# A change to a kernel

A Trainium2 kernel in raw Bass. Each change is traced through the code before it is run; then its result is given, and at the end why.

## The inputs

From the reference program:

~~~python
kernel_name = 'mk_perceiver_d2_seqx_r4_350da2'
~~~

The reference program's inputs, by name, type and shape:

~~~text
x: float32 [16, 64, 256]
ctx_1024: float32 [16, 1601, 256]
L0_xattn_wq: float32 [256, 256]
L0_xattn_bq: float32 [256]
L0_xattn_wk: float32 [256, 256]
L0_xattn_bk: float32 [256]
L0_xattn_wv: float32 [256, 256]
L0_xattn_bv: float32 [256]
L0_xattn_wo: float32 [256, 256]
L0_xattn_bo: float32 [256]
L0_attn_context: float32 [2, 512, 192]
L0_attn_Wq: float32 [256, 1024]
L0_attn_Wk: float32 [192, 1024]
L0_attn_Wv: float32 [192, 1024]
L0_attn_Wout: float32 [1024, 256]
L0_attn_bout: float32 [256]
L0_ffn_gate_w1: float32 [256, 256]
L0_ffn_gate_b1: float32 [256]
L0_ffn_gate_w2: float32 [8, 256]
L0_ffn_gate_b2: float32 [8]
L0_ffn_W1: float32 [1024, 256]
L0_ffn_b1: float32 [1024]
L0_ffn_W2: float32 [256, 1024]
L0_ffn_b2: float32 [256]
L0_ffn_TW1: float32 [8, 1024, 256]
L0_ffn_Tb1: float32 [8, 1024]
L0_ffn_TW2: float32 [8, 256, 1024]
L0_ffn_Tb2: float32 [8, 256]
L1_xattn_Wq: float32 [256, 256]
L1_xattn_bq: float32 [256]
L1_xattn_Wk: float32 [16, 256]
L1_xattn_bk: float32 [16]
L1_xattn_Wv: float32 [16, 256]
L1_xattn_bv: float32 [16]
L1_xattn_Wo: float32 [256, 256]
L1_xattn_bo: float32 [256]
L1_attn_Wq: float32 [256, 256]
L1_attn_bq: float32 [256]
L1_attn_Wk: float32 [256, 256]
L1_attn_bk: float32 [256]
L1_attn_Wv: float32 [256, 256]
L1_attn_bv: float32 [256]
L1_attn_Wo: float32 [256, 256]
L1_attn_bo: float32 [256]
L1_attn_slopes: float32 [16]
L1_ffn_ln1_w: float32 [256]
L1_ffn_ln2_w: float32 [256]
L1_ffn_Wq: float32 [256, 256]
L1_ffn_Wk: float32 [256, 64]
L1_ffn_Wv: float32 [256, 64]
L1_ffn_Wo: float32 [256, 256]
L1_ffn_Wr: float32 [256, 8]
L1_ffn_Wg: float32 [8, 256, 512]
L1_ffn_Wu: float32 [8, 256, 512]
L1_ffn_Wd: float32 [8, 512, 256]
~~~

## The kernel

This version passes the check below. Parts that the changes do not touch are left out, as marked.

~~~python
from contextlib import ExitStack, contextmanager
import numpy as np
import concourse.bass as bass
from concourse import mybir
F32 = mybir.dt.float32
I32 = mybir.dt.int32
ALU = mybir.AluOpType
ACT = mybir.ActivationFunctionType
AX = mybir.AxisListType.X
P = 128
BATCH, SEQ, DIM = 16, 64, 256
TOKENS = BATCH * SEQ
TILES = TOKENS // P
CHUNKS = DIM // P
BANK = 512
HALVES = TOKENS // BANK
HEADS, HEAD_DIM = 16, 16
PAIRS = HEADS // 2
GROUP_PAIRS = 4
GROUPS = 2
GROUP_HEADS = 8
KEYS = 1601
KEY_TILES = -(-KEYS // P)
KEYS_PADDED = KEY_TILES * P
LAST_KEYS = KEYS - (KEY_TILES - 1) * P
LN_EPS = 1e-5
# ... lines 27 to 29 left out
        self.nc, self.dram = nc, dram
        self.counted = []
# ... lines 32 to 35 left out
        numbers, self.counted = sorted(self.counted), []
# ... lines 37 to 42 left out
    def sbuf(self, stack, name, shape, dtype=F32):
        return stack.enter_context(self.nc.sbuf_tensor(name, shape, dtype))
    def banks(self, stack, name, n):
        return stack.enter_context(self.nc.psum_tensor(name, [P, n, BANK], F32))
    def sem(self, stack, name):
        semaphore = stack.enter_context(self.nc.semaphore(name))
        self.counted.append(semaphore.num)
        return semaphore
def norm_block(core, name, src, dst, dst_t, centered, feature_scale=None, loads=(), fills=(), again=None, bulk=None, moments_ready=False,
               tasks=(), copies=(), copies_after=0, pool_program=None, task_loads=0):
    nc = core.nc
    rounds = 1 if again is None else 2
    last_rows = dst if again is None else again
    with ExitStack() as stack:
        stats, moments = core.stats, core.moments
        units = 2
        spread = [core.sbuf(stack, f"{name}_spread{i}", [P, 3, TILES]) for i in range(rounds)]
        rstd = [core.sbuf(stack, f"{name}_rstd{i}", [P, TILES]) for i in range(rounds)]
        turned = core.banks(stack, f"{name}_turned", 4)
        loaded = core.sem(stack, f"{name}_loaded")
        tasks_loaded = core.sem(stack, f"{name}_tasks_loaded")
        sums_done = core.sem(stack, f"{name}_sums_done")
        aggregated = core.sem(stack, f"{name}_aggregated")
        own_step = core.sem(stack, f"{name}_own_step")
        spread_ready = core.sem(stack, f"{name}_spread_ready")
        root_ready = core.sem(stack, f"{name}_root_ready")
        first_rows_ready = core.sem(stack, f"{name}_first_rows_ready")
        rows_ready = core.sem(stack, f"{name}_rows_ready")
        turned_ready = core.sem(stack, f"{name}_turned_ready")
        turned_moved = core.sem(stack, f"{name}_turned_moved")
        products_ready = core.sem(stack, f"{name}_products_ready")
        moved = {on: core.sem(stack, f"{name}_moved_{on}") for on in ("dve", "act")}
        copied = core.sem(stack, f"{name}_copied")
        psum = core.banks(stack, f"{name}_psum", 2 * units) if tasks else None
        def moved_count(on, n):
            return sum(task[2] == on for task in tasks[:n])
        def unit(i):
            return psum[:, 2 * (i % units):2 * (i % units) + 2, :]
        with core.block() as block:
# ... lines 82 to 99 left out
            def _(pool):
                for tile, value in fills:
                    nc.gpsimd.memset(tile, value)
                if pool_program is not None:
                    pool.wait_ge(loaded, 16 * (len(loads) - task_loads))
                    pool_program(pool)
# ... lines 106 to 108 left out
                def step(ins):
                    steps[0] += 1
                    ins.then_inc(own_step, 1)
                    dve.wait_ge(own_step, steps[0])
                def inverse_root(i):
                    dve.wait_ge(root_ready, i + 1)
                    step(nc.vector.reciprocal(spread[i][:, 2], spread[i][:, 1]))
                    step(nc.vector.tensor_tensor(spread[i][:, 2], spread[i][:, 2], spread[i][:, 0], ALU.mult))
                    step(nc.vector.tensor_tensor(spread[i][:, 2], spread[i][:, 2], spread[i][:, 1], ALU.add))
                    step(nc.vector.tensor_scalar(spread[i][:, 2], spread[i][:, 2], 0.5, None, ALU.mult))
                    step(nc.vector.reciprocal(rstd[i][:], spread[i][:, 2]))
# ... lines 120 to 158 left out
            def _(pe):
# ... lines 160 to 170 left out
                for i, (products, _, on) in enumerate(tasks):
# ... lines 172 to 178 left out
                    last.then_inc(products_ready, 1)
            @block.scalar
            def _(act):
                for i in range(rounds):
                    act.wait_ge(spread_ready, i + 1)
                    nc.scalar.activation(spread[i][:, 1], spread[i][:, 0], ACT.Sqrt).then_inc(root_ready, 1)
                for half in range(HALVES):
                    act.wait_ge(turned_ready, half + 1)
                    for c in range(CHUNKS):
                        scale = 1.0 if feature_scale is None else feature_scale[:, c:c + 1]
                        last = nc.scalar.activation(dst_t[:, c, half * BANK:(half + 1) * BANK],
                                                    turned[:, HALVES * c + half, :], ACT.Copy if feature_scale is None else ACT.Identity,
                                                    scale=scale)
                    last.then_inc(turned_moved, 1)
                if tasks:
                    act.wait_ge(tasks_loaded, 16 * task_loads)
                for i, (_, move, on) in enumerate(tasks):
# ... lines 196 to 201 stand in the diff
    with ExitStack() as stack:
        psum = core.banks(stack, f"{name}_psum", 2 * units)
        products_ready = core.sem(stack, f"{name}_products_ready")
        moved = {on: core.sem(stack, f"{name}_moved_{on}") for on in ("dve", "act")}
        own_step = core.sem(stack, f"{name}_own_step")
        copied = core.sem(stack, f"{name}_copied")
        def moved_count(i):
            return sum(tasks[k][2] == tasks[i][2] for k in range(i + 1))
        with core.block() as block:
            @block.sync
            def _(sp):
                for tile, view in copies:
                    sp.dma_start(tile, view).then_inc(copied, 16)
                if copies:
                    sp.wait_ge(copied, 16 * len(copies))
# ... lines 217 to 219 left out
            def _(pe):
                for i, (products, _, on) in enumerate(tasks):
                    if i >= units:
                        pe.wait_ge(moved[tasks[i - units][2]], moved_count(i - units))
                    u = 2 * (i % units)
                    for part, lhs_t, rhs, start, stop, _ in products:
                        last = nc.tensor.matmul(part(psum[:, u:u + 2, :]), lhs_t, rhs, start=start, stop=stop)
                    last.then_inc(products_ready, 1)
# ... lines 228 to 230 left out
                def step(ins):
                    steps[0] += 1
                    ins.then_inc(own_step, 1)
                    dve.wait_ge(own_step, steps[0])
# ... lines 235 to 239 left out
            def _(act):
                for i, (_, move, on) in enumerate(tasks):
                    if on == "act":
                        act.wait_ge(products_ready, i + 1)
                        move(psum[:, 2 * (i % units):2 * (i % units) + 2, :], None).then_inc(moved["act"], 1)
def feature_products(weights, m, src_t, chunks=CHUNKS, rows=P, cols=P):
# ... lines 246 to 250 left out
    tasks = []
    for weights, m_tiles, src_t, dst, bias, relu in jobs:
        for m in range(m_tiles):
            def move_dve(unit, step, m=m, dst=dst, bias=bias, relu=relu):
                out = dst[:, m, :].rearrange("p (h n) -> p h n", h=HALVES)
                if bias is None:
                    return nc.vector.tensor_copy(out, unit)
                if relu:
                    return nc.vector.tensor_scalar(out, unit, bias[:, m:m + 1], 0.0, ALU.add, ALU.max)
                return nc.vector.tensor_scalar(out, unit, bias[:, m:m + 1], None, ALU.add)
            def move_act(unit, step, m=m, dst=dst, bias=bias, relu=relu):
                out = dst[:, m, :].rearrange("p (h n) -> p h n", h=HALVES)
                func = ACT.Relu if relu else (ACT.Copy if bias is None else ACT.Identity)
                return nc.scalar.activation(out, unit, func, bias=0.0 if bias is None else bias[:, m:m + 1])
# ... lines 265 to 267 left out
def add_projection(core, name, heads_t, chunks, weights, x, limit=None):
    nc = core.nc
    tasks = []
    for t in range(TILES):
        products = [(lambda u: u[:, 0, 0:DIM], heads_t[:, k, t * P:(t + 1) * P], weights[:, k, :],
                     k == 0, k == chunks - 1, 0) for k in range(chunks)]
        def move(unit, step, t=t):
            added = nc.vector.tensor_tensor(x[:, t, :], unit[:, 0, 0:DIM], x[:, t, :], ALU.add)
            if limit is None:
                step(added)
                step(nc.vector.bn_stats(core.stats[:, t, :], x[:, t, :]))
                return nc.vector.bn_aggr(core.moments[:, t, :], core.stats[:, t, :])
            step(added)
            return nc.vector.tensor_scalar(x[:, t, :], x[:, t, :], -limit, limit, ALU.max, ALU.min)
# ... lines 282 to 288 left out
PAIR_ROWS = 2 * HEAD_DIM
def cross_attention(core):
    nc, dram, x = core.nc, core.dram, core.x
# ... lines 292 to 294 left out
        def sb(stack, name, shape, dtype=F32):
            return core.sbuf(stack, f"{layer}_{name}", shape, dtype)
        wo, wk, wv = (sb(outer, n, [P, CHUNKS, DIM]) for n in ("wo", "wk", "wv"))
        w_shared, b_shared = sb(outer, "w_shared", [P, CHUNKS, PAIR_ROWS]), sb(outer, "b_shared", [P, 1])
        bk, bv = sb(outer, "bk", [P, GROUPS]), sb(outer, "bv", [P, GROUPS])
        heads_t = sb(outer, "heads_t", [P, GROUPS, TOKENS])
        bo = sb(outer, "bo", [P, DIM])
        cross_attention_block(core, layer, x, wo, wk, wv, bk, bv, bo, w_shared, b_shared, scratch, heads_t)
        add_projection(core, f"{layer}_out", heads_t, CHUNKS, wo, x)
def cross_attention_block(core, layer, x, wo, wk, wv, bk, bv, bo, w_shared, b_shared, scratch, heads_t):
    nc, dram = core.nc, core.dram
    SCALE = float(HEAD_DIM) ** -0.5
    CHUNKS_PER_GROUP = len(K_STARTS)
# ... lines 308 to 316 left out
    with ExitStack() as stack:
        def sb(name, shape, dtype=F32):
            return core.sbuf(stack, f"{layer}_{name}", shape, dtype)
        def sem(name):
            return core.sem(stack, f"{layer}_{name}")
        def sem_of_both(name):
            both.append(stack.enter_context(nc.semaphore(f"{layer}_{name}")))
# ... lines 324 to 517 left out
                def _(pool):
                    for i in range(2):
                        nc.gpsimd.memset(q_stack[i][:].bitcast(F32), 0.0).then_inc(zeros_ready, 1)
                    for i in range(2):
                        nc.gpsimd.memset(v_shared[i][:, KEY_TILES - 1, :], 0.0).then_inc(zeros_ready, 1)
                    split_parts(pool, 0)
# ... lines 524 to 558 left out
                    def step(ins):
                        steps[0] += 1
                        ins.then_inc(own_step, 1)
                        dve.wait_ge(own_step, steps[0])
# ... lines 563 to 626 left out
        turned = core.banks(stack, f"{layer}_turned", 2)
# ... lines 628 to 643 left out
        turned_ready = sem("turned_ready")
        turned_moved = sem("turned_moved")
# ... lines 646 to 870 left out
    nc, dram, x = core.nc, core.dram, core.x
    with ExitStack() as outer:
        heads_t = core.sbuf(outer, "wide_heads_t", [P, WIDE_HEADS, TOKENS])
# ... lines 874 to 884 left out
                    (tile[h][:], dram[f"L0_attn_{n}"][h]) for h in range(2) for tile, n in ((w_q, "wq"), (w_k, "wk"), (w_v, "wv"))])
# ... lines 886 to 888 left out
    nc, dram, x = core.nc, core.dram, core.x
# ... lines 890 to 894 left out
        def sb(name, shape):
            return core.sbuf(stack, f"wide_{name}", shape)
        def sem(name):
            return core.sem(stack, f"wide_{name}")
        q_t = [sb(f"q_t{i}", [P, TOKENS]) for i in range(2)]
        k_t = [sb(f"k_t{i}", [P, WIDE_KEYS]) for i in range(2)]
# ... lines 901 to 903 left out
        stats = [sb(f"stats{i}", [P, 4]) for i in range(2)]
        scores = [core.banks(stack, f"wide_scores{i}", 2) for i in range(2)]
        turned = core.banks(stack, "wide_turned", 2)
# ... lines 907 to 918 left out
        turned_ready = sem("turned_ready")
        turned_moved = sem("turned_moved")
# ... lines 921 to 938 left out
            def _(pool):
                pool.wait_ge(out_loaded, 32)
                nc.gpsimd.tensor_tensor(x[:], x[:], bout[:].unsqueeze(1).to_broadcast([P, TILES, DIM]), ALU.add)
# ... lines 942 to 970 left out
                def turn(h, t):
                    n = TILES * h + t
                    pe.wait_ge(probs_ready, n + 1)
                    if not (isinstance(h, int) and n == 0):
                        pe.wait_ge(turned_moved, n)
                    for i in range(WIDE_KEY_TILES):
                        last = nc.tensor.transpose(turned[:, i // 4, (i % 4) * P:(i % 4 + 1) * P],
                                                   probs[t % 2][:, i * P:(i + 1) * P], core.ident[:])
                    last.then_inc(turned_ready, 1)
# ... lines 980 to 1088 left out
    nc, dram, x = core.nc, core.dram, core.x
    with ExitStack() as outer:
        def sb(stack, name, shape):
            return core.sbuf(stack, f"ffn_{name}", shape)
        xn_t, gate_t = (sb(outer, n, [P, CHUNKS, TOKENS]) for n in ("xn_t", "gate_t"))
# ... lines 1094 to 1098 left out
            xn = sb(inner, "xn", [P, TILES, DIM])
# ... lines 1100 to 1106 left out
def merged_ffn_block(core, xn_t, gate_t, gate_tiles):
    nc, dram, x = core.nc, core.dram, core.x
    with ExitStack() as stack:
        def sb(name, shape):
            return core.sbuf(stack, f"ffn_{name}", shape)
        def sem(name):
            return core.sem(stack, f"ffn_{name}")
# ... lines 1114 to 1122 left out
        spread = sb("spread", [P, BATCH, SPREAD])
# ... lines 1124 to 1136 left out
        spread_ready = sem("spread_ready")
# ... lines 1138 to 1151 left out
        with core.block() as block:
# ... lines 1153 to 1299 left out
            def _(act):
                act.wait_ge(bias_1_ready, 1)
                for m in range(HIDDEN_TILES):
                    for half in range(HALVES):
                        act.wait_ge(up_done, HALVES * m + half + 1)
                        for i in range(BATCH // HALVES):
                            b = half * (BATCH // HALVES) + i
                            last = nc.scalar.activation(hidden_t[:, m, b * SEQ:(b + 1) * SEQ],
                                                        up_psum[:, half, i * SEQ:(i + 1) * SEQ], ACT.Gelu_apprx_tanh,
                                                        bias=bias_1[:, m, b:b + 1])
                        last.then_inc(hidden_ready, 1)
SPLIT_ROWS = 4 * HEAD_DIM
SHARED_BUFFERS = 3
CHUNKS_OF_KEYS = len(K_STARTS)
def shared_attention(core):
    nc, dram, x = core.nc, core.dram, core.x
    scratch = nc.dram_tensor("q_scratch", [2, CHUNKS, P, TOKENS], F32, kind="Internal").ap()
# ... lines 1317 to 1323 stand in the diff
        k = [sb(outer, f"k{i}", [P, EVEN_KEYS], F32R) for i in range(SHARED_BUFFERS)]
        q = [sb(outer, f"q{i}", [P, HEADS, SEQ], F32R) for i in range(SHARED_BUFFERS)]
        wq, bq = sb(outer, "wq", [P, CHUNKS, DIM]), sb(outer, "bq", [P, CHUNKS])
        norm_block(core, "shared_norm", x, core.hn, core.hn_t, True, moments_ready=True,
                   fills=[(t[SPLIT_ROWS:].bitcast(F32), 0.0) for t in (*k, *q)],
                   loads=[(t[:], dram[f"L1_xattn_{n}"]) for t, n in ((wq, "wq"), (wo, "wo"), (bq, "bq"), (bv, "bv"))]
# ... lines 1330 to 1336 stand in the diff
    RING_UNITS = 2 * PAIRS
    COLUMN_TILES = 4
    TILE_COLS = HEADS * SEQ // COLUMN_TILES
    BUFFERS = SHARED_BUFFERS
# ... lines 1341 to 1345 left out
    with ExitStack() as stack:
        def sb(name, shape, dtype=F32):
            return core.sbuf(stack, f"shared_{name}", shape, dtype)
        def sem(name):
            return core.sem(stack, f"shared_{name}")
# ... lines 1351 to 1356 left out
        rows = sb("rows", [P, 2, COLUMN_TILES, HEAD_DIM])
# ... lines 1358 to 1360 left out
        parts = [core.h[:].rearrange("p t n -> p (t n)").rearrange("p (c n) -> p c n", c=CHUNKS).bitcast(F32R),
                 heads_t[:].bitcast(F32R)]
# ... lines 1363 to 1374 left out
        loaded = [sem(f"loaded{i}") for i in range(BUFFERS)]
# ... lines 1376 to 1387 left out
        rows_ready = sem("rows_ready")
# ... lines 1389 to 1397 left out
        with core.block() as block:
# ... lines 1399 to 1614 left out
            def _(act):
# ... lines 1616 to 1620 left out
                def batch(b):
                    for t in range(KEY_TILES):
# ... lines 1623 to 1626 left out
                        for h in range(2):
                            act.wait_ge(scored, 2 * n + h + 1)
                            nc.scalar.activation(exps[n % 2][0:m, h * BANK:(h + 1) * BANK], scores[0:m, h, :],
                                                 ACT.Exp, scale=SCALE).then_inc(exps_done, 1)
                        if t == MAXIMA_STEP and b + 1 < BATCH:
                            move_maxima(b + 1)
                for i, (m, half) in enumerate(query_units):
                    act.wait_ge(queries_ready, i + 1)
                    nc.scalar.activation(parts[0][:, m, half * BANK:(half + 1) * BANK], ring[:, i, :], ACT.Identity,
                                         bias=bq[:, m:m + 1]).then_inc(high_ready, 1)
                act.wait_ge(v1_loaded, 16)
                nc.scalar.activation(v[:, :, 0:KEY_TILES - 1, 0:HEAD_DIM], v1[:, :, 0:KEY_TILES - 1, :], ACT.Copy)
                nc.scalar.activation(v[0:LAST_KEYS, :, KEY_TILES - 1, 0:HEAD_DIM], v1[0:LAST_KEYS, :, KEY_TILES - 1, :],
                                     ACT.Copy).then_inc(values_placed, 1)
                move_maxima(0)
                for b in range(BATCH):
                    batch(b)
def value_tasks(nc, xn_t, wv, v):
    tasks = []
# ... lines 1646 to 1663 stand in the diff
    VALUE_COLS = HEAD_DIM + 1
    TURNED_HEADS = 256
    with ExitStack() as stack:
        def sb(n, shape):
            return core.sbuf(stack, f"{name}_{n}", shape)
        def sem(n):
            return core.sem(stack, f"{name}_{n}")
# ... lines 1671 to 1677 left out
        turned = core.banks(stack, f"{name}_turned", 2)
# ... lines 1679 to 1686 left out
        turned_ready = sem("turned_ready")
        turned_moved = sem("turned_moved")
        weighed_ready = sem("weighed_ready")
        inverse_ready = sem("inverse_ready")
# ... lines 1691 to 1704 stand in the diff
                    nc.gpsimd.tensor_tensor(core.x[:], core.x[:], out_bias[:].unsqueeze(1).to_broadcast([P, TILES, DIM]), ALU.add)
# ... lines 1706 to 1711 stand in the diff
                        for i in range(2):
                            b = 2 * u + i
                            last = nc.tensor.matmul(scores[u % 2][i * SEQ:(i + 1) * SEQ, g, :].rearrange("p (j k) -> p j k", k=SEQ),
                                                    q_t[:, g, b * SEQ:(b + 1) * SEQ],
                                                    core.k_blocks[:, g, :, b * SEQ:(b + 1) * SEQ], start=True, stop=True,
                                                    skip_group_check=True)
                    last.then_inc(scored, 1)
                def turn(u):
                    for half in range(2):
                        pe.wait_ge(exp_done, 2 * u + half + 1)
                        if u > 0:
                            pe.wait_ge(turned_moved, 2 * (u - 1) + half + 1)
# ... lines 1724 to 1726 left out
                        last.then_inc(turned_ready, 1)
# ... lines 1728 to 1801 left out
            def _(act):
                def exp(u):
# ... lines 1804 to 1811 left out
                    nc.scalar.activation(probs[u % 2][:, GROUP_HEADS:], logits[u % 2][:, GROUP_HEADS:], ACT.Exp,
                                         scale=-1.0).then_inc(exp_done, 1)
                def move_turned(u):
                    for half in range(2):
                        act.wait_ge(turned_ready, 2 * u + half + 1)
                        if u > 0:
                            act.wait_ge(weighed_ready, u)
                        nc.scalar.activation(probs_t[:, half * HALF_PAIRS:(half + 1) * HALF_PAIRS, :].rearrange("p n q -> p (n q)"),
                                             turned[:, half, :], ACT.Copy).then_inc(turned_moved, 1)
                exp(0)
                for u in range(UNITS):
                    if u + 1 < UNITS:
                        exp(u + 1)
                    move_turned(u)
def alibi_attention(core):
    nc, dram, x = core.nc, core.dram, core.x
# ... lines 1828 to 1853 stand in the diff
LIMIT = 100.0
def rotary_tasks(core, name, stack, xn_t, weights, swapped, cos, sin, dst):
# ... lines 1856 to 1875 stand in the diff
    nc, dram, x, h, hn, hn_t = core.nc, core.dram, core.x, core.h, core.hn, core.hn_t
    with ExitStack() as inner:
        def sb(stack, name, shape):
            return core.sbuf(stack, f"moe_{name}", shape)
        wq, wq_swapped, wk, wk_swapped, wv = (
            sb(inner, n, [P, CHUNKS, DIM]) for n in ("wq", "wq_swapped", "wk", "wk_swapped", "wv"))
        cos, sin = sb(inner, "cos", [P, SEQ]), sb(inner, "sin", [P, SEQ])
        causal = sb(inner, "causal", [P, HEADS, SEQ])
# ... lines 1884 to 1901 stand in the diff
        w_in = core.sbuf(stack, "experts_w_in", [P, EXPERTS, 2, CHUNKS, EXPERT_HIDDEN])
        w_out = core.sbuf(stack, "experts_w_out", [P, EXPERTS, EXPERT_TILES, DIM])
        by_slot = core.sbuf(stack, "moe_by_slot", [P, 2, SLOT_TILES])
        sources, targets = (core.sbuf(stack, f"moe_{n}", [P, SLOT_TILES], I32) for n in ("sources", "targets"))
        tile_expert = core.sbuf(stack, "moe_tile_expert", [P, SLOT_TILES], I32)
        weights_loaded = stack.enter_context(nc.semaphore("experts_weights_loaded"))
        choice_block(core, w_in, w_out, weights_loaded, by_slot, sources, targets, tile_expert)
        experts_block(core, w_in, w_out, weights_loaded, by_slot[:, 1, :], sources, targets, tile_expert, out)
def choice_block(core, w_in, w_out, weights_loaded, by_slot, sources, targets, tile_expert):
    nc, dram, h, hn, hn_t, wo, router = core.nc, core.dram, core.h, core.hn, core.hn_t, core.wo, core.router
    heads_t = hn[:].rearrange("p t n -> p (t n)").rearrange("p (c n) -> p c n", c=CHUNKS)
# ... lines 1913 to 1917 left out
        def sb(name, s):
            return core.sbuf(stack, f"router_{name}", s)
        def sem(name):
            return core.sem(stack, f"router_{name}")
        stats, moments = core.stats, core.moments
        spread, rstd = sb("spread", [P, 3, TILES]), sb("rstd", [P, TILES])
# ... lines 1924 to 1937 left out
        turned = [core.banks(stack, f"router_turned{i}", 1) for i in range(2)]
# ... lines 1939 to 1941 left out
        filled = slot_psum[:, 0, 0:2 * SLOT_TILES]
# ... lines 1943 to 1952 left out
        turned_ready = sem("turned_ready")
        turned_moved = sem("turned_moved")
        logits_ready = sem("logits_ready")
        sums_done = sem("sums_done")
        moments_ready = sem("moments_ready")
        spread_ready = sem("spread_ready")
        root_ready = sem("root_ready")
        rstd_ready = sem("rstd_ready")
        rows_ready = sem("rows_ready")
# ... lines 1962 to 1968 left out
        own_step = sem("own_step")
        with core.block() as block:
            @block.sync
            def _(sp):
                sp.dma_start(ranks[:], dram["ranks"]).then_inc(ranks_loaded, 16)
                for e in range(EXPERTS):
                    if e == FIRST_EXPERTS:
                        sp.wait_ge(rows_ready, TILES)
                    sp.dma_start(w_in[:, e], dram["expert_in"][e]).then_inc(weights_loaded, 16)
                    sp.dma_start(w_out[:, e], dram["expert_out"][e]).then_inc(weights_loaded, 16)
# ... lines 1979 to 1987 left out
                def turn(t):
                    pe.wait_ge(h_ready, t + 1)
                    if t >= 2:
                        pe.wait_ge(turned_moved, t - 1)
                    for c in range(CHUNKS):
                        last = nc.tensor.transpose(turned[t % 2][:, 0, c * P:(c + 1) * P], h[:, t, c * P:(c + 1) * P], core.ident[:])
                    last.then_inc(turned_ready, 1)
# ... lines 1995 to 2038 left out
                def step(ins):
                    steps[0] += 1
                    ins.then_inc(own_step, 1)
                    dve.wait_ge(own_step, steps[0])
# ... lines 2043 to 2141 left out
def experts_block(core, w_in, w_out, weights_loaded, shares, sources, targets, tile_expert, out):
    nc, x, h = core.nc, core.x, core.h
    IN_BUFFERS, OUT_BUFFERS = 4, 3
    LAST_UNITS = TILES // 2
    with ExitStack() as stack:
        def sb(name, shape):
            return core.sbuf(stack, f"experts_{name}", shape)
        def sem(name):
            return core.sem(stack, f"experts_{name}")
        rows = [sb(f"rows{i}", [P, DIM]) for i in range(IN_BUFFERS)]
# ... lines 2152 to 2327 left out
def perceiver(nc, dram, out):
    core = Core(nc, dram)
    with ExitStack() as stack:
        core.x = core.sbuf(stack, "x", [P, TILES, DIM])
        core.ident = core.sbuf(stack, "ident", [P, P])
        core.even_head = core.sbuf(stack, "even_head", [P, 1])
        core.stats, core.moments = core.sbuf(stack, "stats", [P, TILES, 6]), core.sbuf(stack, "moments", [P, TILES, 2])
        core.odd_head = core.sbuf(stack, "odd_head", [P, 1])
        core.v1_scratch = nc.dram_tensor("v1_scratch", [BATCH, P, KEY_TILES * HEAD_DIM], F32, kind="Internal").ap()
        core.k1_scratch = nc.dram_tensor("k1_scratch", [BATCH, 2, HEAD_DIM, len(K_STARTS), BANK], F32, kind="Internal").ap()
# ... lines 2338 to 2340 left out
        core.h = core.sbuf(stack, "moe_h", [P, TILES, DIM])
        core.hn, core.hn_t = core.sbuf(stack, "moe_hn", [P, TILES, DIM]), core.sbuf(stack, "moe_hn_t", [P, CHUNKS, TOKENS])
        core.ln1 = core.sbuf(stack, "moe_ln1", [P, CHUNKS])
        core.ln2, core.router = core.sbuf(stack, "moe_ln2", [P, CHUNKS]), core.sbuf(stack, "moe_router", [P, CHUNKS, EXPERTS])
        core.order = core.sbuf(stack, "moe_order", [P, EXPERTS])
        core.wo = core.sbuf(stack, "moe_wo", [P, CHUNKS, DIM])
        core.rows = nc.dram_tensor("moe_rows", [TOKENS, DIM], F32, kind="Internal").ap()
# ... lines 2348 to 2353 stand in the diff
        moe_experts(core, out)
def chunked(w, rows=P):
    k = w.shape[0]
    return w.reshape(k // rows, rows, w.shape[1]).transpose(1, 0, 2)
def column(b):
# ... lines 2359 to 2444 left out
def kernel(**inputs):
# ... lines 2446 to 2449 left out
    dram = {k[3:]: nc.dram_tensor(k, v.shape, mybir.dt.from_np(v.dtype), kind="ExternalInput").ap()
# ... lines 2451 to 2456 left out
~~~

## The check

Each version is built for the chip and then run in the instruction-level simulator with its race detector on. The run must end, and the outputs must be finite and agree with the reference within bounds. A version can fail by a data race, a semaphore race, a deadlock, NaN or inf, wrong values, a read of memory that it has not written, or a refusal by the build. The simulator fills memory that was never written with NaN and refuses most reads of bytes that still belong to an earlier tile.

## Change 1, to the kernel above

~~~diff
--- before.py
+++ after.py
@@ -196,6 +196,185 @@
                     if on == "act":
                         act.wait_ge(products_ready, i + 1)
                         move(unit(i), None).then_inc(moved["act"], 1)
+def joint_block(core, name, heads_t, chunks, weights, dst, dst_t, feature_scale=None, again=None, loads=(), task_loads=0, fills=(),
+                tasks=(), unit_banks=1, turn_after=2, copies=(), keys_copied=None, copies_after=(), pool_program=None):
+    nc, x = core.nc, core.x
+    stats, moments = core.stats, core.moments
+    rounds = 1 if again is None else 2
+    last_rows = dst if again is None else again
+    per_half = TILES // HALVES
+    slots = 4 // unit_banks
+    with ExitStack() as stack:
+        spread = [[core.sbuf(stack, f"{name}_spread{i}{h}", [P, 3, per_half]) for h in range(HALVES)] for i in range(rounds)]
+        rstd = [[core.sbuf(stack, f"{name}_rstd{i}{h}", [P, per_half]) for h in range(HALVES)] for i in range(rounds)]
+        psum = core.banks(stack, f"{name}_psum", 4)
+        turned = core.banks(stack, f"{name}_turned", 4)
+        loaded = core.sem(stack, f"{name}_loaded")
+        tasks_loaded = core.sem(stack, f"{name}_tasks_loaded")
+        row_done = core.sem(stack, f"{name}_row_done")
+        row_added = core.sem(stack, f"{name}_row_added")
+        own_step = core.sem(stack, f"{name}_own_step")
+        spread_ready = [core.sem(stack, f"{name}_spread_ready{i}") for i in range(rounds)]
+        root_ready = [core.sem(stack, f"{name}_root_ready{i}") for i in range(rounds)]
+        rows_ready = core.sem(stack, f"{name}_rows_ready")
+        turned_ready = core.sem(stack, f"{name}_turned_ready")
+        turned_moved = core.sem(stack, f"{name}_turned_moved")
+        products_ready = core.sem(stack, f"{name}_products_ready")
+        moved = {on: core.sem(stack, f"{name}_moved_{on}") for on in ("dve", "act")}
+        def moved_count(on, n):
+            return sum(task[2] == on for task in tasks[:n])
+        def unit(i):
+            return psum[:, unit_banks * (i % slots):unit_banks * (i % slots + 1), :]
+        with core.block() as block:
+            @block.sync
+            def _(sp):
+                for i, (tile, view) in enumerate(loads):
+                    sp.dma_start(tile, view).then_inc(tasks_loaded if i < task_loads else loaded, 16)
+                for half, (half_copies, n) in enumerate(zip(copies, copies_after)):
+                    for on in ("dve", "act"):
+                        if moved_count(on, n):
+                            sp.wait_ge(moved[on], moved_count(on, n))
+                    for tile, view in half_copies:
+                        sp.dma_start(tile, view).then_inc(keys_copied[half], 16)
+                sp.wait_ge(tasks_loaded, 16 * task_loads)
+                if len(loads) > task_loads:
+                    sp.wait_ge(loaded, 16 * (len(loads) - task_loads))
+            @block.gpsimd
+            def _(pool):
+                for tile, value in fills:
+                    nc.gpsimd.memset(tile, value)
+                if pool_program is not None:
+                    pool.wait_ge(loaded, 16 * (len(loads) - task_loads))
+                    pool_program(pool)
+            @block.tensor
+            def _(pe):
+                def turn(half):
+                    for t in range(half * per_half, (half + 1) * per_half):
+                        pe.wait_ge(rows_ready, t + 1)
+                        for c in range(CHUNKS):
+                            last = nc.tensor.transpose(turned[:, HALVES * c + half, (t % per_half) * P:(t % per_half + 1) * P],
+                                                       last_rows[:, t, c * P:(c + 1) * P], core.ident[:])
+                    last.then_inc(turned_ready, 1)
+                def run_task(i):
+                    products, _, _, half = tasks[i]
+                    if i < slots:
+                        pe.wait_ge(row_added, per_half + unit_banks * (i + 1))
+                    else:
+                        on = tasks[i - slots][2]
+                        pe.wait_ge(moved[on], moved_count(on, i - slots + 1))
+                    pe.wait_ge(turned_moved, half + 1)
+                    for part, lhs_t, rhs, start, stop in products:
+                        last = nc.tensor.matmul(part(unit(i)), lhs_t, rhs, start=start, stop=stop)
+                    last.then_inc(products_ready, 1)
+                for t in range(TILES):
+                    if t >= 4:
+                        pe.wait_ge(row_added, t - 3)
+                    for k in range(chunks):
+                        last = nc.tensor.matmul(psum[:, t % 4, 0:DIM], heads_t[:, k, t * P:(t + 1) * P], weights[:, k, :],
+                                                start=k == 0, stop=k == chunks - 1)
+                    last.then_inc(row_done, 1)
+                turn(0)
+                pe.wait_ge(tasks_loaded, 16 * task_loads)
+                for i in range(turn_after):
+                    run_task(i)
+                turn(1)
+                for i in range(turn_after, len(tasks)):
+                    run_task(i)
+            @block.vector
+            def _(dve):
+                steps = [0]
+                def step(ins):
+                    steps[0] += 1
+                    ins.then_inc(own_step, 1)
+                    dve.wait_ge(own_step, steps[0])
+                def inverse_root(i, half):
+                    tile = spread[i][half]
+                    dve.sem_inc(spread_ready[i], 1)
+                    dve.wait_ge(root_ready[i], half + 1)
+                    step(nc.vector.reciprocal(tile[:, 2], tile[:, 1]))
+                    step(nc.vector.tensor_tensor(tile[:, 2], tile[:, 2], tile[:, 0], ALU.mult))
+                    step(nc.vector.tensor_tensor(tile[:, 2], tile[:, 2], tile[:, 1], ALU.add))
+                    step(nc.vector.tensor_scalar(tile[:, 2], tile[:, 2], 0.5, None, ALU.mult))
+                    step(nc.vector.reciprocal(rstd[i][half][:], tile[:, 2]))
+                for half in range(HALVES):
+                    rows = range(half * per_half, (half + 1) * per_half)
+                    variance = moments[:, half * per_half:(half + 1) * per_half, 1]
+                    for t in rows:
+                        dve.wait_ge(row_done, t + 1)
+                        nc.vector.tensor_tensor(x[:, t, :], psum[:, t % 4, 0:DIM], x[:, t, :], ALU.add).then_inc(row_added, 1)
+                        dve.wait_ge(row_added, t + 1)
+                        step(nc.vector.bn_stats(stats[:, t, :], x[:, t, :]))
+                        nc.vector.bn_aggr(moments[:, t, :], stats[:, t, :]).then_inc(own_step, 1)
+                        steps[0] += 1
+                    dve.wait_ge(own_step, steps[0])
+                    step(nc.vector.tensor_scalar(spread[0][half][:, 0], variance, LN_EPS, None, ALU.add))
+                    inverse_root(0, half)
+                    for t in rows:
+                        ins = nc.vector.tensor_scalar(dst[:, t, :], x[:, t, :], moments[:, t, 0:1],
+                                                      rstd[0][half][:, t % per_half:t % per_half + 1], ALU.subtract, ALU.mult)
+                        if again is None:
+                            ins.then_inc(rows_ready, 1)
+                        else:
+                            ins.then_inc(own_step, 1)
+                            steps[0] += 1
+                    if again is not None:
+                        step(nc.vector.tensor_tensor(spread[1][half][:, 0], variance, rstd[0][half][:], ALU.mult))
+                        step(nc.vector.tensor_tensor(spread[1][half][:, 0], spread[1][half][:, 0], rstd[0][half][:], ALU.mult))
+                        step(nc.vector.tensor_scalar(spread[1][half][:, 0], spread[1][half][:, 0], LN_EPS, None, ALU.add))
+                        inverse_root(1, half)
+                        for t in rows:
+                            nc.vector.tensor_scalar(again[:, t, :], dst[:, t, :], rstd[1][half][:, t % per_half:t % per_half + 1],
+                                                    None, ALU.mult).then_inc(rows_ready, 1)
+                dve.wait_ge(tasks_loaded, 16 * task_loads)
+                for i, (_, move, on, _) in enumerate(tasks):
+                    if on == "dve":
+                        dve.wait_ge(products_ready, i + 1)
+                        move(unit(i), step).then_inc(moved["dve"], 1)
+            @block.scalar
+            def _(act):
+                def root(i, half):
+                    act.wait_ge(spread_ready[i], half + 1)
+                    nc.scalar.activation(spread[i][half][:, 1], spread[i][half][:, 0], ACT.Sqrt).then_inc(root_ready[i], 1)
+                def move_turned(half):
+                    act.wait_ge(turned_ready, half + 1)
+                    for c in range(CHUNKS):
+                        scale = 1.0 if feature_scale is None else feature_scale[:, c:c + 1]
+                        last = nc.scalar.activation(dst_t[:, c, half * BANK:(half + 1) * BANK], turned[:, HALVES * c + half, :],
+                                                    ACT.Copy if feature_scale is None else ACT.Identity, scale=scale)
+                    last.then_inc(turned_moved, 1)
+                def run_moves(first, end):
+                    for i in range(first, end):
+                        _, move, on, _ = tasks[i]
+                        if on == "act":
+                            act.wait_ge(products_ready, i + 1)
+                            move(unit(i), None).then_inc(moved["act"], 1)
+                for i in range(rounds):
+                    root(i, 0)
+                move_turned(0)
+                for i in range(rounds):
+                    root(i, 1)
+                act.wait_ge(tasks_loaded, 16 * task_loads)
+                run_moves(0, turn_after)
+                move_turned(1)
+                run_moves(turn_after, len(tasks))
+def half_products(weights, m, src_t, half, chunks=CHUNKS):
+    return [(lambda u: u[:, 0, :], weights[:, k, m * P:(m + 1) * P], src_t[:, k, half * BANK:(half + 1) * BANK],
+             k == 0, k == chunks - 1) for k in range(chunks)]
+def half_tasks(core, weights, src_t, dst, bias, relu, half, engines):
+    nc = core.nc
+    tasks = []
+    for m in range(CHUNKS):
+        def move_dve(unit, step, m=m):
+            out = dst[:, m, half * BANK:(half + 1) * BANK]
+            if relu:
+                return nc.vector.tensor_scalar(out, unit[:, 0, :], bias[:, m:m + 1], 0.0, ALU.add, ALU.max)
+            return nc.vector.tensor_scalar(out, unit[:, 0, :], bias[:, m:m + 1], None, ALU.add)
+        def move_act(unit, step, m=m):
+            return nc.scalar.activation(dst[:, m, half * BANK:(half + 1) * BANK], unit[:, 0, :], ACT.Relu if relu else ACT.Identity,
+                                        bias=bias[:, m:m + 1])
+        on = engines[m % len(engines)]
+        tasks.append((half_products(weights, m, src_t, half), move_dve if on == "dve" else move_act, on, half))
+    return tasks
 def dense_block(core, name, tasks, copies=(), pool_program=None):
     nc = core.nc
     units = 4
@@ -1317,7 +1496,7 @@
     with ExitStack() as outer:
         def sb(stack, name, shape, dtype=F32):
             return core.sbuf(stack, f"shared_{name}", shape, dtype)
-        wo, heads_t = sb(outer, "wo", [P, CHUNKS, DIM]), sb(outer, "heads_t", [P, CHUNKS, TOKENS])
+        wo, heads_t = core.shared_wo, core.heads_t
         bv, bo = sb(outer, "bv", [P, 1]), sb(outer, "bo", [P, DIM])
         v = sb(outer, "v", [P, BATCH, KEY_TILES, 2 * HEAD_DIM])
         v1 = sb(outer, "v1", [P, BATCH, KEY_TILES, HEAD_DIM])
@@ -1330,7 +1509,6 @@
                    + [(bo[:], dram["L1_xattn_bo"].partition_broadcast(P)), (core.ln1[:], dram["L1_ffn_ln1"]),
                       (core.ln2[:], dram["L1_ffn_ln2"])])
         shared_attention_block(core, k, q, wq, bq, v, v1, bv, bo, scratch, heads_t)
-        add_projection(core, "shared_out", heads_t, CHUNKS, wo, x)
 def shared_attention_block(core, k, q, wq, bq, v, v1, bv, bo, scratch, heads_t):
     nc = core.nc
     SCALE = float(HEAD_DIM) ** -0.5
@@ -1646,18 +1824,20 @@
     per_unit = 4
     for b0 in range(0, BATCH, per_unit):
         products = [(lambda u, i=i, e=e: u[e * SEQ:(e + 1) * SEQ, 0, i * P:(i + 1) * P],
-                     xn_t[:, k, (b0 + i) * SEQ:(b0 + i + 1) * SEQ], wv[:, k, e * P:(e + 1) * P], k == 0, k == CHUNKS - 1, b0 * HALVES // BATCH)
+                     xn_t[:, k, (b0 + i) * SEQ:(b0 + i + 1) * SEQ], wv[:, k, e * P:(e + 1) * P], k == 0, k == CHUNKS - 1)
                     for i in range(per_unit) for k in range(CHUNKS) for e in range(2)]
         def move(unit, step, b0=b0):
             return nc.scalar.activation(v[:, b0:b0 + per_unit, :, 0:HEAD_DIM].rearrange("p b n d -> p (b n) d"),
                                         unit[:, 0, :].rearrange("p (n d) -> p n d", d=HEAD_DIM), ACT.Copy)
-        tasks.append((products, move, "act"))
+        tasks.append((products, move, "act", b0 * HALVES // BATCH))
     return tasks
 def key_block_copies(core, k_t):
-    return [(core.k_blocks[j * HEAD_DIM:(j + 1) * HEAD_DIM, :, j, :], k_t[j * HEAD_DIM:(j + 1) * HEAD_DIM, :, :])
-            for j in range(GROUP_HEADS)]
-def self_attention_block(core, name, q_t, v, bias, bv, heads_t, fills=(), out_bias=None):
+    return [[(core.k_blocks[j * HEAD_DIM:(j + 1) * HEAD_DIM, :, j, half * BANK:(half + 1) * BANK],
+              k_t[j * HEAD_DIM:(j + 1) * HEAD_DIM, :, half * BANK:(half + 1) * BANK]) for j in range(GROUP_HEADS)]
+            for half in range(HALVES)]
+def self_attention_block(core, name, q_t, v, bias, bv, heads_t, keys_copied, out_bias=None):
     nc = core.nc
+    core.counted += [copied.num for copied in keys_copied]
     SCALE = float(HEAD_DIM) ** -0.5
     UNITS = BATCH // 2
     HALF_PAIRS = PAIRS // 2
@@ -1691,14 +1871,11 @@
         mixed_ready = sem("mixed_ready")
         heads_turned_ready = sem("heads_turned_ready")
         heads_ready = sem("heads_ready")
-        filled = sem("filled")
         with core.block() as block:
             @block.sync
             def _(sp):
-                for tile, view in fills:
-                    sp.dma_start(tile, view).then_inc(filled, 16)
-                if fills:
-                    sp.wait_ge(filled, 16 * len(fills))
+                for copied in keys_copied:
+                    sp.wait_ge(copied, 16 * GROUP_HEADS)
             @block.gpsimd
             def _(pool):
                 if out_bias is not None:
@@ -1706,6 +1883,7 @@
             @block.tensor
             def _(pe):
                 def score(u):
+                    pe.wait_ge(keys_copied[u * HALVES // UNITS], 16 * GROUP_HEADS)
                     if u >= 2:
                         pe.wait_ge(logits_ready, u - 1)
                     for g in range(GROUPS):
@@ -1828,26 +2006,33 @@
     with ExitStack() as stack:
         def sb(name, shape):
             return core.sbuf(stack, f"alibi_{name}", shape)
-        wq, wk, wv, wo = (sb(n, [P, CHUNKS, DIM]) for n in ("wq", "wk", "wv", "wo"))
+        wq, wk, wv = (sb(n, [P, CHUNKS, DIM]) for n in ("wq", "wk", "wv"))
+        wo, heads_t = core.alibi_wo, core.heads_t
         bq, bk, bv = (sb(n, [P, CHUNKS]) for n in ("bq", "bk", "bv"))
         bo = sb("bo", [P, DIM])
         distance, slopes = sb("distance", [P, SEQ]), sb("slopes", [P, HEADS])
         bias = sb("bias", [P, HEADS, SEQ])
         xn, xn_t = sb("xn", [P, TILES, DIM]), sb("xn_t", [P, CHUNKS, TOKENS])
         q_t, k_t = sb("q_t", [P, CHUNKS, TOKENS]), sb("k_t", [P, CHUNKS, TOKENS])
-        v, heads_t = sb("v", [P, BATCH, PAIRS, HEAD_DIM + 1]), sb("heads_t", [P, CHUNKS, TOKENS])
+        v = sb("v", [P, BATCH, PAIRS, HEAD_DIM + 1])
+        keys_copied = [stack.enter_context(nc.semaphore(f"alibi_keys_copied{i}")) for i in range(HALVES)]
         def make_bias(pool):
             nc.gpsimd.tensor_tensor(bias[:], distance[:].unsqueeze(1).to_broadcast([P, HEADS, SEQ]),
                                     slopes[:].unsqueeze(2).to_broadcast([P, HEADS, SEQ]), ALU.mult)
-        norm_block(core, "alibi_norm", x, xn, xn_t, True, fills=[(v[:, :, :, HEAD_DIM:HEAD_DIM + 1], 1.0)],
-                   loads=[(t[:], dram[f"L1_attn_{n}"]) for t, n in ((wk, "wk"), (bk, "bk"), (wq, "wq"), (bq, "bq"), (wv, "wv"),
-                                                                    (wo, "wo"), (bv, "bv"))]
-                   + [(distance[:], dram["distance"]), (slopes[:], dram["L1_attn_slopes"].partition_broadcast(P)),
-                      (bo[:], dram["L1_attn_bo"].partition_broadcast(P))],
-                   moments_ready=True, tasks=feature_tasks(core, [(wk, CHUNKS, xn_t, k_t, bk, False), (wq, CHUNKS, xn_t, q_t, bq, False)])
-                   + value_tasks(nc, xn_t, wv, v), task_loads=5, copies=key_block_copies(core, k_t), copies_after=CHUNKS, pool_program=make_bias)
-        self_attention_block(core, "alibi", q_t, v, bias, bv, heads_t, [], bo)
-        add_projection(core, "alibi_out", heads_t, CHUNKS, wo, x)
+        tasks = []
+        for half in range(HALVES):
+            tasks += half_tasks(core, wk, xn_t, k_t, bk, False, half, ("act",))
+            tasks += half_tasks(core, wq, xn_t, q_t, bq, False, half, ("act",) if half == 0 else ("dve",))
+            tasks += [task for task in value_tasks(nc, xn_t, wv, v) if task[3] == half]
+        per_half = len(tasks) // HALVES
+        joint_block(core, "alibi_joint", heads_t, CHUNKS, core.shared_wo, xn, xn_t, fills=[(v[:, :, :, HEAD_DIM:HEAD_DIM + 1], 1.0)],
+                    loads=[(t[:], dram[f"L1_attn_{n}"]) for t, n in ((wk, "wk"), (bk, "bk"), (wq, "wq"), (bq, "bq"), (wv, "wv"),
+                                                                     (wo, "wo"), (bv, "bv"))]
+                    + [(distance[:], dram["distance"]), (slopes[:], dram["L1_attn_slopes"].partition_broadcast(P)),
+                       (bo[:], dram["L1_attn_bo"].partition_broadcast(P))],
+                    task_loads=5, tasks=tasks, turn_after=4, copies=key_block_copies(core, k_t), keys_copied=keys_copied,
+                    copies_after=(CHUNKS, per_half + CHUNKS), pool_program=make_bias)
+        self_attention_block(core, "alibi", q_t, v, bias, bv, heads_t, keys_copied, bo)
 EXPERTS = 8
 EXPERT_HIDDEN = 512
 EXPERT_TILES = EXPERT_HIDDEN // P
@@ -1856,20 +2041,20 @@
     nc = core.nc
     parts = [[core.sbuf(stack, f"{name}_part_{n}{i}", [P, BANK // SEQ, SEQ]) for n in ("cos", "sin")] for i in range(2)]
     tasks = []
-    for m in range(CHUNKS):
-        for h in range(HALVES):
+    for h in range(HALVES):
+        for m in range(CHUNKS):
             products = [(lambda u, i=i: u[:, i, :], w[:, k, m * P:(m + 1) * P], xn_t[:, k, h * BANK:(h + 1) * BANK],
-                         k == 0, k == CHUNKS - 1, h) for i, w in enumerate((weights, swapped)) for k in range(CHUNKS)]
+                         k == 0, k == CHUNKS - 1) for i, w in enumerate((weights, swapped)) for k in range(CHUNKS)]
             def move(unit, step, m=m, h=h):
                 views = [unit[:, i, :].rearrange("p (b s) -> p b s", s=SEQ) for i in range(2)]
                 shape = [P, BANK // SEQ, SEQ]
-                part_cos, part_sin = parts[h % 2]
+                part_cos, part_sin = parts[m % 2]
                 nc.vector.tensor_tensor(part_cos[:], views[0], cos[:].unsqueeze(1).to_broadcast(shape), ALU.mult)
                 step(nc.vector.tensor_tensor(part_sin[:], views[1], sin[:].unsqueeze(1).to_broadcast(shape), ALU.mult))
                 last = nc.vector.tensor_tensor(dst[:, m, h * BANK:(h + 1) * BANK].rearrange("p (b s) -> p b s", s=SEQ),
                                                part_cos[:], part_sin[:], ALU.add)
                 return last
-            tasks.append((products, move, "dve"))
+            tasks.append((products, move, "dve", h))
     return tasks
 SLOT_TILES = TOKENS * 2 // P + EXPERTS - 1
 def moe_attention(core):
@@ -1884,18 +2069,21 @@
         q_t, k_t = sb(inner, "q_t", [P, CHUNKS, TOKENS]), sb(inner, "k_t", [P, CHUNKS, TOKENS])
         v = sb(inner, "v", [P, BATCH, PAIRS, HEAD_DIM + 1])
         heads_t = hn[:].rearrange("p t n -> p (t n)").rearrange("p (c n) -> p c n", c=CHUNKS)
-        norm_block(core, "moe_norm", x, h, hn_t, True, core.ln1, again=hn, fills=[(v[:, :, :, HEAD_DIM:HEAD_DIM + 1], 1.0)],
-                   loads=[(t[:], dram[f"L1_ffn_{n}"]) for t, n in (
-                       (wk, "wk"), (wk_swapped, "wk_swapped"))]
-                   + [(cos[:], dram["cos"]), (sin[:], dram["sin"])]
-                   + [(t[:], dram[f"L1_ffn_{n}"]) for t, n in (
-                       (wq, "wq"), (wq_swapped, "wq_swapped"), (wv, "wv"), (core.wo, "wo"), (core.router, "router"))]
-                   + [(causal[:], dram["causal"]), (core.order[:], dram["order"])],
-                   moments_ready=True, task_loads=7,
-                   tasks=rotary_tasks(core, "moe_k", inner, hn_t, wk, wk_swapped, cos, sin, k_t)
-                   + rotary_tasks(core, "moe_q", inner, hn_t, wq, wq_swapped, cos, sin, q_t) + value_tasks(nc, hn_t, wv, v),
-                   copies=key_block_copies(core, k_t), copies_after=CHUNKS * HALVES)
-        self_attention_block(core, "moe_attn", q_t, v, causal, None, heads_t)
+        keys_copied = [inner.enter_context(nc.semaphore(f"moe_keys_copied{i}")) for i in range(HALVES)]
+        products = (rotary_tasks(core, "moe_k", inner, hn_t, wk, wk_swapped, cos, sin, k_t)
+                    + rotary_tasks(core, "moe_q", inner, hn_t, wq, wq_swapped, cos, sin, q_t) + value_tasks(nc, hn_t, wv, v))
+        tasks = [task for half in range(HALVES) for task in products if task[3] == half]
+        per_half = len(tasks) // HALVES
+        joint_block(core, "moe_joint", core.heads_t, CHUNKS, core.alibi_wo, h, hn_t, core.ln1, again=hn,
+                    fills=[(v[:, :, :, HEAD_DIM:HEAD_DIM + 1], 1.0)],
+                    loads=[(t[:], dram[f"L1_ffn_{n}"]) for t, n in ((wk, "wk"), (wk_swapped, "wk_swapped"))]
+                    + [(cos[:], dram["cos"]), (sin[:], dram["sin"])]
+                    + [(t[:], dram[f"L1_ffn_{n}"]) for t, n in (
+                        (wq, "wq"), (wq_swapped, "wq_swapped"), (wv, "wv"), (core.wo, "wo"), (core.router, "router"))]
+                    + [(causal[:], dram["causal"]), (core.order[:], dram["order"])],
+                    task_loads=7, tasks=tasks, unit_banks=2, turn_after=2, copies=key_block_copies(core, k_t), keys_copied=keys_copied,
+                    copies_after=(CHUNKS, per_half + CHUNKS))
+        self_attention_block(core, "moe_attn", q_t, v, causal, None, heads_t, keys_copied)
 def moe_experts(core, out):
     nc, dram = core.nc, core.dram
     with ExitStack() as stack:
@@ -2348,6 +2536,8 @@
         core.found = nc.dram_tensor("moe_found", [1 + 2 * TOKENS, DIM], F32, kind="Internal").ap()
         with ExitStack() as late:
             core.k_blocks = core.sbuf(late, "k_blocks", [P, GROUPS, GROUP_HEADS, TOKENS])
+            core.heads_t = core.sbuf(late, "heads_t", [P, CHUNKS, TOKENS])
+            core.shared_wo, core.alibi_wo = (core.sbuf(late, f"{n}_wo", [P, CHUNKS, DIM]) for n in ("shared", "alibi"))
             shared_attention(core)
             alibi_attention(core)
             moe_attention(core)
~~~

### Trace

1. The diff in order.
   - New `joint_block`: output projection, layer norm and the next projections in one block. It uses 4 `psum` banks and 4 `turned` banks, per-half `spread`/`rstd`, and new semaphores.
   - New `half_products` and `half_tasks`.
   - Shared attention takes `core.shared_wo` and `core.heads_t`, and loses its `add_projection`.
   - `value_tasks` yields 5-entry products and 4-entry tasks.
   - `key_block_copies` returns one list per half.
   - `self_attention_block` takes `keys_copied` and loses `filled`.
   - Alibi and MoE attention call `joint_block`.
   - `rotary_tasks` goes half by half, with `parts[m % 2]`.
   - `core.heads_t` and the two `wo` tiles are allocated under `late`.

2. PSUM capacity and row slots. 4 + 4 banks is exactly the 8 banks of 2 KiB. Rows write `psum[:, t % 4, 0:DIM]`. For t=4 PE waits `row_added` >= 1, so row 0 has left bank 0; t=7 waits for 4. DVE waits `row_done` >= t+1 before reading. No bank is read and written at once in this phase.

3. Does the first task in a bank overtake a row? With `unit_banks=1`, `pe.wait_ge(row_added, per_half + unit_banks * (i + 1))` gives 5, 6, 7, 8 for i=0..3; row_added 5 means row 4 has left bank 0. With `unit_banks=2`, slots=2 and the waits are 6 and 8: task 0 takes banks 0-1 after rows 4 and 5, task 1 takes banks 2-3 after rows 6 and 7. Exact in both cases.

4. Alibi tasks. `value_tasks` has b0 = 0, 4, 8, 12, so halves 0, 0, 1, 1. Each half holds 2 k, 2 q, 2 v: 12 tasks, with 0-7, 10 and 11 on act and 8, 9 on dve. Task 4 waits moved["act"] >= 1, task 8 waits act >= 5 for task 4, task 11 waits act >= 8 for task 7. Each wait names the task that last held the bank.

5. Can the engines block each other in alibi? PE does rows 0..7, needing only DVE adds of rows 0..3, then `turn(0)`. DVE half 0 needs `root_ready[0]` >= 1, ACT's first action. ACT then takes `move_turned(0)`, which needs `turn(0)`. DVE proceeds to half 1 and waits for root 2, which ACT issues straight after. Tasks 0..3 need row_added 8 and turned_moved 1, and ACT moves them. `turn(1)` follows task 3, and ACT's `move_turned(1)` follows move 3. Task 6 waits turned_moved 2, which is reached. The orders agree.

6. The same for MoE, rounds=2, turn_after=2. ACT runs root(0,0), root(1,0), move_turned(0), root(0,1), root(1,1), and DVE asks in that order. Tasks per half are k, k, q, q on dve and v, v on act. Tasks 0 and 1 need no move before `turn(1)`. Task 2 waits dve >= 1; DVE starts its moves after all norm rows, which need only roots. Task 4 waits dve >= 3, task 6 waits act >= 1 after products_ready 5, task 8 waits dve >= 5. DVE's move of task 6 waits products_ready 7, which PE reaches. No cycle.

7. DVE counting. `bn_aggr` adds to `own_step` without a wait, and the next `step` waits for the whole count, so it includes that increment. After the four rows `dve.wait_ge(own_step, steps[0])` precedes the read of `variance`. `dve.sem_inc(spread_ready[i], 1)` is a bare increment; the Trainium skill (PSUM page) warns that a sequencer increment is no completion signal. Is the spread write finished? The preceding `step(...)` waited on its completion, so it is. With `again`, the dst rows count into `own_step` before the following step waits on them.

8. Transposes. `turned[:, HALVES * c + half, ...]` uses banks 0, 2 for half 0 and 1, 3 for half 1, so ACT reading half 0 never meets PE writing half 1. `rows_ready` gets 8 increments from one FIFO engine.

9. Key copies. Alibi `copies_after` is (2, 8): the first wait is act 2, the second act 8 (six of half 0, then two k). MoE gives dve 2, then dve 6 and act 2. All k columns of the half are in `k_t` by then. Each half gets 8 DMAs on its own semaphore, 128 in full, and PE waits `16 * GROUP_HEADS` before `score`. Index `u * HALVES // UNITS` is 0 for u=0..3 and 1 for u=4..7; u=3 covers batches 6, 7, columns 384..511, inside half 0.

10. Does a clear destroy `keys_copied` between blocks? The names come from `nc.semaphore` and enter `core.counted` only inside `self_attention_block`, so the joint block does not hold them. The block helper's own lines are partly left out; `numbers, self.counted = sorted(self.counted), []` stands four unseen lines after the field, and sems are always counted before `core.block()`, so a clear after the body fits. There SP waits both to 128, so the clear comes after every increment. `k_t` lives in the outer stack, so late DMAs read live bytes.

11. Tuple shapes. `joint_block` unpacks five product entries and four task entries; `half_products`, `value_tasks` and `rotary_tasks` agree. `norm_block` and `dense_block` keep six and three, and their printed remaining callers use `feature_tasks` and `add_projection`. Lambdas bind `i` and `e`, and moves bind `m`, `b0` or `h`.

12. Value groups share a bank: order e0, e1 at k=0, then k=1, on partitions 0-63 and 64-127. By the Trainium skill's PSUM page a start clears only the written quadrants of the bank, so e1's start leaves e0's open sum alone, and the next i starts after the previous i is complete.

13. Rotary buffers. Order h0m0, h0m1, h1m0, h1m1 with `parts[m % 2]` alternates as before, and k and q have separate parts. Reuse comes on the same FIFO engine after an intervening step.

14. Who writes the moved names? `core.shared_wo` is loaded in `shared_norm`; `core.alibi_wo` is among the alibi loads, and SP waits `loaded` before the block ends. `core.heads_t` is written by shared attention, read by alibi's rows, rewritten by alibi attention, read by MoE's rows. `core.ln1` is loaded in `shared_norm`. Pool's `x` bias add sits in other blocks.

15. Space. Shared and alibi attention each grow about 2 KiB, for the other layer's `wo`. MoE grows 12 KiB, but its printed tiles come to roughly 166 KiB before the attention block's own. Shared's full total has left-out tiles and cannot be formed.

16. The riskiest new access is PE reading `k_blocks` written by DMAs of the previous block. It is closed by `pe.wait_ge(keys_copied[u * HALVES // UNITS], 16 * GROUP_HEADS)`. Bank handover is closed by the `row_added` formula. What remains open is the unseen clear order and shared-layer space. The forecast is a pass.

Verdict before the run: it passes the check (chance of passing: 85 in 100).

### Result

The version passed the check.

## Why change 1 passed

A near version failed with a semaphore race:

~~~text
SemaphoreRace: PE (I-20849) waits for semaphore $121 alibi_keys_copied >= 128, which can be met by SP (I-20521) (incremented it to 16), SP (I-20522) (incremented it to 32), SP (I-20523) (incremented it to 48), SP (I-20524) (incremented it to 64), SP (I-20525) (incremented it to 80), SP (I-20526) (incremented it to 96), SP (I-20527) (incremented it to 112), SP (I-20528) (incremented it to 128) and also by SP (I-20530) (incremented it to 144), SP (I-20531) (incremented it to 160), SP (I-20532) (incremented it to 176), SP (I-20533) (incremented it to 192), SP (I-20534) (incremented it to 208), SP (I-20535) (incremented it to 224), SP (I-20536) (incremented it to 240), SP (I-20537) (incremented  [cut]
~~~

From that version to this one:

~~~diff
--- before.py
+++ after.py
@@ -231,10 +231,10 @@
                 for i, (tile, view) in enumerate(loads):
                     sp.dma_start(tile, view).then_inc(tasks_loaded if i < task_loads else loaded, 16)
-                for half_copies, n in zip(copies, copies_after):
+                for half, (half_copies, n) in enumerate(zip(copies, copies_after)):
                     for on in ("dve", "act"):
                         if moved_count(on, n):
                             sp.wait_ge(moved[on], moved_count(on, n))
                     for tile, view in half_copies:
-                        sp.dma_start(tile, view).then_inc(keys_copied, 16)
+                        sp.dma_start(tile, view).then_inc(keys_copied[half], 16)
                 sp.wait_ge(tasks_loaded, 16 * task_loads)
                 if len(loads) > task_loads:
@@ -1838,5 +1838,5 @@
 def self_attention_block(core, name, q_t, v, bias, bv, heads_t, keys_copied, out_bias=None):
     nc = core.nc
-    core.counted.append(keys_copied.num)
+    core.counted += [copied.num for copied in keys_copied]
     SCALE = float(HEAD_DIM) ** -0.5
     UNITS = BATCH // 2
@@ -1875,5 +1875,6 @@
             @block.sync
             def _(sp):
-                sp.wait_ge(keys_copied, 16 * GROUP_HEADS * HALVES)
+                for copied in keys_copied:
+                    sp.wait_ge(copied, 16 * GROUP_HEADS)
             @block.gpsimd
             def _(pool):
@@ -1883,5 +1884,5 @@
             def _(pe):
                 def score(u):
-                    pe.wait_ge(keys_copied, 16 * GROUP_HEADS * (u * HALVES // UNITS + 1))
+                    pe.wait_ge(keys_copied[u * HALVES // UNITS], 16 * GROUP_HEADS)
                     if u >= 2:
                         pe.wait_ge(logits_ready, u - 1)
@@ -2015,5 +2016,5 @@
         q_t, k_t = sb("q_t", [P, CHUNKS, TOKENS]), sb("k_t", [P, CHUNKS, TOKENS])
         v = sb("v", [P, BATCH, PAIRS, HEAD_DIM + 1])
-        keys_copied = stack.enter_context(nc.semaphore("alibi_keys_copied"))
+        keys_copied = [stack.enter_context(nc.semaphore(f"alibi_keys_copied{i}")) for i in range(HALVES)]
         def make_bias(pool):
             nc.gpsimd.tensor_tensor(bias[:], distance[:].unsqueeze(1).to_broadcast([P, HEADS, SEQ]),
@@ -2069,5 +2070,5 @@
         v = sb(inner, "v", [P, BATCH, PAIRS, HEAD_DIM + 1])
         heads_t = hn[:].rearrange("p t n -> p (t n)").rearrange("p (c n) -> p c n", c=CHUNKS)
-        keys_copied = inner.enter_context(nc.semaphore("moe_keys_copied"))
+        keys_copied = [inner.enter_context(nc.semaphore(f"moe_keys_copied{i}")) for i in range(HALVES)]
         products = (rotary_tasks(core, "moe_k", inner, hn_t, wk, wk_swapped, cos, sin, k_t)
                     + rotary_tasks(core, "moe_q", inner, hn_t, wq, wq_swapped, cos, sin, q_t) + value_tasks(nc, hn_t, wv, v))
~~~

The easiest place to break was the handover of `k_blocks`: `joint_block` starts the key copies, and `score` in the next block reads them.

The near version put both halves on one semaphore. Its PE wait for half 0 was `16 * GROUP_HEADS * (u * HALVES // UNITS + 1)`, which is 128. The message lists the eight increments from 16 to 128, and then 144 and upwards from further SP copies, as able to meet that wait. SP starts the second group after waits on `moved`, never on the first group's completion, so both groups can be in flight.

The Trainium skill's DMA page gives the rule: with two DMAs in flight on one semaphore, a later one's early engine completions can fill the count before the earlier data has landed. It asks for one semaphore per in-flight slot.

Here `.then_inc(keys_copied[half], 16)` gives each half its own semaphore. Exactly eight copies raise it, so `pe.wait_ge(keys_copied[u * HALVES // UNITS], 16 * GROUP_HEADS)` is met at 128 only when all eight have landed. SP also waits for both semaphores before the attention block ends, and `core.counted += [copied.num for copied in keys_copied]` registers them only there.

On a chip. No chip run of this version is shown, and a pass in the simulator leaves that open.

The trace in hindsight. The forecast was right. Step 9 decided it: eight DMAs per half "on its own semaphore, 128 in full", with index 0 for u = 0 to 3 and 1 for u = 4 to 7. It did not say what a shared semaphore would break; the near version shows that.

One clause of step 11 goes past the print: after the change no printed call passes `feature_tasks`, and no call of `dense_block` is printed; the pass shows that the tuple shapes fit. The recount agrees on the `row_added` waits 5 to 8 and 6, 8, on `copies_after` (2, 8), and on about 166 KiB for MoE.

Step 10 rested on left-out lines of the block helper, and step 15 on left-out tiles. The pass settles both for the build and the simulator: the kernel fitted, and no clear was reported as racing.

To carry over. When a change lets a later block wait for only the first of several groups of DMAs in flight, check that each group has its own semaphore and that the wait equals that group's full count.
